# A change to a kernel

A Trainium2 kernel in raw Bass. Each change is traced through the code before it is run; then its result is given, and at the end why.

## The inputs

From the reference program:

~~~python
kernel_name = 'mk_xattn_ffn_d1_seqx_r8_d8a6bd'
~~~

The reference program's inputs, by name, type and shape:

~~~text
x: float32 [4, 512, 128]
ctx_1024: float32 [4, 154, 128]
mask_SxS2_ik0: int32 [512, 154]
L0_xattn_Wq: float32 [128, 128]
L0_xattn_bq: float32 [128]
L0_xattn_Wk: float32 [128, 128]
L0_xattn_bk: float32 [128]
L0_xattn_Wv: float32 [128, 128]
L0_xattn_bv: float32 [128]
L0_xattn_Wo: float32 [128, 128]
L0_xattn_bo: float32 [128]
L0_ffn_Wg: float32 [128, 16]
L0_ffn_W1: float32 [16, 128, 256]
L0_ffn_b1: float32 [16, 256]
L0_ffn_W11: float32 [16, 128, 256]
L0_ffn_b11: float32 [16, 256]
L0_ffn_W2: float32 [16, 256, 128]
L0_ffn_b2: float32 [16, 128]
L0_ffn_Ws1: float32 [128, 512]
L0_ffn_bs1: float32 [512]
L0_ffn_Ws11: float32 [128, 512]
L0_ffn_bs11: float32 [512]
L0_ffn_Ws2: float32 [512, 128]
L0_ffn_bs2: float32 [128]
~~~

## The kernel

This version passes the check below. Parts that the changes do not touch are left out, as marked.

~~~python
from contextlib import ExitStack
import concourse.bass as bass
from concourse import mybir
ALU = mybir.AluOpType
ACT = mybir.ActivationFunctionType
AX = mybir.AxisListType
F32 = mybir.dt.float32
F32R = mybir.dt.float32r
BF16 = mybir.dt.bfloat16
I32 = mybir.dt.int32
U32 = mybir.dt.uint32
P = 128
B, S, D = 4, 512, 128
NH, DK = 16, 8
SK = 154
SKP = 160
NG, HG = 4, 4
# ... lines 18 to 20 left out
QT = S // P
# ... lines 22 to 58 left out
class Chain:
    def __init__(self, eng, sem):
        self.eng, self.sem, self.base, self.i, self.per, self.k = eng, sem, 0, 0, 0, 0
    def then(self, ins):
        self.k += 1
        ins.then_inc(self.sem, 1)
        self.eng.wait_ge(self.sem, self.i * self.per + (self.base + self.k))
# ... lines 66 to 70 left out
def reach(eng, sem, i, per, k):
    if isinstance(i, int) and i * per + k <= 0:
        return
    eng.wait_ge(sem, i * per + k)
def first_of(i):
    return isinstance(i, int) and i == 0
def block_of(n):
    return 4 * GROUPS[n // 4] + n % 4
def rung(n):
    return sum(block_of(i) >= NE for i in range(n))
def build(nc, x, ctx_t, wq, wk, wv, wo, mask_q, mask_k, bias_cols, bv_rows, bo_rows, bs_rows, wg,
          w_shared, w_up, w_down, consts, out):
    stack = ExitStack()
    with stack:
        def sb(name, shape, dt=F32):
            return stack.enter_context(nc.sbuf_tensor(name, shape, dt))
        def sem(name):
            return stack.enter_context(nc.semaphore(name))
        slot_dram = nc.dram_tensor("slot_rows", (SLOTS, XW), F32, kind="Internal").ap()
        result_dram = nc.dram_tensor("result_rows", (SLOTS + 2 * TOK, D), F32, kind="Internal").ap()
        w_dram = nc.dram_tensor("w_biased", (NE, P, WU), F32, kind="Internal").ap()
        cst = sb("cst", [P, C_END])
        vec = sb("vec", [P, V_END])
        xs = sb("xs", [P, NT, D])
        x_hi, x_lo = sb("x_hi", [P, TOK], F32R), sb("x_lo", [P, TOK], F32R)
        bn, mv = sb("bn", [P, NT, 6]), sb("mv", [P, NT, 2])
        std, rstd, nmr = sb("std", [P, NT]), sb("rstd", [P, NT]), sb("nmr", [P, NT])
        xr = [sb(f"xr{k}", [P, NT, XW]) for k in range(2)]
        lg, top, one1, one2, scr2 = (sb(n, [P, NT, NE]) for n in ("lg", "top", "one1", "one2", "scr2"))
        m1, m2, mi, g1, g2, ex = (sb(n, [P, NT]) for n in ("m1", "m2", "mi", "g1", "g2", "ex"))
        sel = sb("sel", [P, NT, NE], BF16)
        cum, nb, thr = (sb(n, [P, B + 1, NE]) for n in ("cum", "nb", "thr"))
        end, delta, q_new, q_jump = (sb(n, [P, B, NE]) for n in ("end", "delta", "q_new", "q_jump"))
        q_last, q_step = sb("q_last", [P, B + 1, NE]), sb("q_step", [P, NE])
        rank, piece = sb("rank", [P, QT, NE]), sb("piece", [P, QT, NE])
        scr, past = sb("scr", [P, NE, NE]), sb("past", [P, B, NE])
        te_part, te_one, te_col = sb("te_part", [P, B]), sb("te_one", [P, B + 1]), sb("te_col", [P, 1])
        slot_f, slot = sb("slot_f", [P, 2, NT]), sb("slot", [P, 2, NT], U32)
# ... lines 109 to 114 stand in the diff
        up_b, one_b = sb("up_b", [P, P], BF16), sb("one_b", [P, P], BF16)
        w = sb("w", [P, 2, 2, 2 * H], F32R)
        wd = sb("wd", [P, NE, 2 * D])
        wr = sb("wr", [P, NE, WU])
        y_b = sb("y_b", [P, 2, D])
        attention = ExitStack()
        def sa(name, shape, dt=F32):
            return attention.enter_context(nc.sbuf_tensor(name, shape, dt))
        bor, row_nan = sa("bor", [P, D]), sa("row_nan", [P, QT])
        row_any, row_inv = sa("row_any", [P, QT]), sa("row_inv", [P, QT])
        wo_s, bvr, ctx_s = sa("wo_s", [P, D]), sa("bvr", [P, D]), sa("ctx_s", [P, B, CW])
        identb = sa("identb", [P, P], BF16)
        mq_b, mk_b = sa("mq_b", [P, QT, SK], BF16), sa("mk_b", [P, S], BF16)
        wq_hi, wq_lo = sa("wq_hi", [P, NG * P], F32R), sa("wq_lo", [P, NG * P], F32R)
        wk_hi, wk_lo = sa("wk_hi", [P, NG * P], F32R), sa("wk_lo", [P, NG * P], F32R)
        wv_hi, wv_lo = sa("wv_hi", [P, D], F32R), sa("wv_lo", [P, D], F32R)
        mbq, mbk = sa("mbq", [P, NG]), sa("mbk", [P, NG])
        mpad = sa("mpad", [P, 2, QT, P])
        vx, vl = sa("vx", [P, NH, 32]), sa("vl", [P, NG, HG, 32])
        c_hi, c_lo = sa("c_hi", [P, CW], F32R), sa("c_lo", [P, CW], F32R)
        k_part, k_stack = sa("k_part", [P, 2, SKP], F32R), sa("k_stack", [P, 2, SKP])
        ks, ksl = sa("ks", [P, NH, SKP], F32R), sa("ksl", [P, NG, HG, 32], F32R)
        v_all = sa("v_all", [P, 2, D])
        q_part, qs = sa("q_part", [P, 2, S], F32R), sa("qs", [P, NG, S], F32R)
        setup = ExitStack()
        def ss(name, shape, dt=F32):
            return setup.enter_context(nc.sbuf_tensor(name, shape, dt))
        wq_raw, wk_raw, wv_raw = ss("wq_raw", [P, NG * P]), ss("wk_raw", [P, NG * P]), ss("wv_raw", [P, D])
        mq_raw, mk_raw = ss("mq_raw", [P, QT, SK], I32), ss("mk_raw", [P, S], I32)
        setup.close()
        pf = sa("pf", [P, RP, S])
        o_s = sa("o_s", [P, S])
        rinv = sa("rinv", [P, QT, HG])
        on = sa("on", [P, QT, D])
        attention.close()
        te = sb("te", [1, TILES], I32)
        xg = sb("xg", [P, 2, 4, XW])
        wu = sb("wu", [P, RW, WU])
        x_t = sb("x_t", [P, 2, 4 * P])
        gate, dest = sb("gate", [P, TILES]), sb("dest", [P, TILES], U32)
        e_s, e_h = sb("e_s", [P, 2, H]), sb("e_h", [P, RH, H])
        yo = sb("yo", [P, 4, D])
        xo = sb("xo", [P, NT, 2, D])
        f_s, f_h = sb("f_s", [P, 2, S]), sb("f_h", [P, RF, S])
        ps = stack.enter_context(nc.psum_tensor("ps", [P, 8, 512], F32))
        Q_, M_, KS_, ST_, O_, T_ = 0, 1, 2, 4, 6, 7
        AB_, SUM_ = 2, (0, 6)
        TX_, A_, B_, Y_ = 0, 2, 4, 6
        (ld_x, ld_c, ld_w, ld_m, ld_ctx, ld_b, zeroed, dve_step, cleared, scanned, consts_done, whi_done, ln_var, ln_std, ln_step, normed, turned_mm, turned_hi, turned_lo, lgt_mm,
         xn_done, xt_done, xhi_done, xlo_done, ctx_hi_done, ctx_split, k_mm,
         k_part_done, k_stack_done, ks_done, ksl_done, v_mm, v_done, rinv_done, vx_done, vl_done, q_mm,
         q_part_done, qs_done, smax_mm, max_done, mt_mm, qmax_done, st_mm, exp_done, pv_mm, os_done, ot_mm,
         on_done, ont_mm, ont_done, x1_mm, x1_done, w_split, lg_done, ex_in, ex_done, copied, sel_done,
         rank_mm, rank_read, slots_done, sent, tile_known, te_summed, te_mm, a_mm, b_mm, silu_done, h_done, w2_mm,
         x2_done, tx_mm, xgt_done, meta_done, gate_mm, lin_mm, esilu_done, eh_done,
         ey_mm, yo_done, out_done, stored, ld_wk, ld_wq, ld_xr, ld_cr, ld_wr, pool_cleared, bias_done, wlo_done, scaled, biased, w_kept, y_summed, ld_d) = (sem(n) for n in (
            "ld_x ld_c ld_w ld_m ld_ctx ld_b zeroed dve_step cleared scanned "
            "consts_done whi_done ln_var ln_std ln_step normed turned_mm turned_hi turned_lo lgt_mm "
            "xn_done xt_done xhi_done xlo_done ctx_hi_done ctx_split k_mm k_part_done "
            "k_stack_done ks_done ksl_done v_mm v_done rinv_done vx_done vl_done q_mm q_part_done qs_done smax_mm "
            "max_done mt_mm qmax_done st_mm exp_done pv_mm os_done ot_mm on_done ont_mm ont_done x1_mm x1_done "
            "w_split lg_done ex_in ex_done copied sel_done rank_mm rank_read slots_done sent tile_known te_summed te_mm a_mm b_mm "
            "silu_done h_done w2_mm x2_done tx_mm xgt_done meta_done "
            "gate_mm lin_mm esilu_done eh_done ey_mm yo_done out_done stored ld_wk ld_wq ld_xr ld_cr ld_wr pool_cleared bias_done wlo_done scaled biased w_kept y_summed ld_d").split())
        ld_f = [sem(f"ld_f{par}") for par in range(2)]
        ld_g = [sem(f"ld_g{par}") for par in range(2)]
        ld_u = [sem(f"ld_u{r}") for r in range(RW)]
        ld_r = [sem(f"ld_r{c}") for c in range(B)]
        returned = [sem(f"returned{r}") for r in range(4)]
        ident = cst[:, C_ID:C_ID + P]
        def up_weights(n):
            e = block_of(n)
            return wr[:, e, :] if e < NE else wu[:, rung(n) % RW, :]
        block = stack.enter_context(nc.Block())
        @block.sync
        def _(sp):
            sp.dma_start(xs[:, 0:QT, :], x[:, 0:QT, :]).then_inc(ld_x, 16)
            sp.dma_start(cst[:, :], consts).then_inc(ld_c, 16)
            sp.dma_start(wk_raw[:, :], wk).then_inc(ld_wk, 16)
            sp.dma_start(wq_raw[:, :], wq).then_inc(ld_wq, 16)
            sp.dma_start(vec[:, :], bias_cols).then_inc(ld_c, 16)
            sp.dma_start(ctx_s[:, 0:1, :], ctx_t[:, 0:1, :]).then_inc(ld_ctx, 16)
            sp.dma_start(mq_raw[:, :, :], mask_q).then_inc(ld_m, 16)
            sp.dma_start(mk_raw[:, :], mask_k).then_inc(ld_m, 16)
            for dst, src in ((wv_raw, wv), (bvr, bv_rows), (wg_s, wg)):
                sp.dma_start(dst[:, :], src).then_inc(ld_w, 16)
            sp.dma_start(xs[:, QT:NT, :], x[:, QT:NT, :]).then_inc(ld_xr, 16)
            sp.dma_start(ctx_s[:, 1:B, :], ctx_t[:, 1:B, :]).then_inc(ld_cr, 16)
            for dst, src in ((bor, bo_rows), (wo_s, wo)):
                sp.dma_start(dst[:, :], src).then_inc(ld_wr, 16)
            for e in range(2):
                sp.dma_start(w_raw[:, e, :], w_shared[e, :, :]).then_inc(ld_f[e], 16)
            sp.dma_start(bsr[:, :], bs_rows).then_inc(ld_b, 16)
            sp.dma_start(wd[:, :, :], w_down.rearrange("e p n -> p e n")).then_inc(ld_d, 16)
            sp.dma_start(wr[:, :, :], w_up.rearrange("e p n -> p e n")).then_inc(ld_d, 16)
            sp.wait_ge(pool_cleared, 1)
            sp.dma_start(slot_dram.rearrange("(p a s) n -> p a (s n)", p=P, s=FILL),
                         zero[:, :].unsqueeze(1).to_broadcast([P, TILES // FILL, FILL * XW])).then_inc(zeroed, 16)
            rows = slot_dram.rearrange("(g j p) n -> g p j n", p=P, j=4)
            def load_rows(g):
# ... lines 215 to 219 left out
            def load_weights(d):
                n = block_of(ring[d])
                e = sp.value_load(te[0:1, n:n + 1], min_val=0, max_val=NE - 1)
                if d >= RW:
                    sp.wait_ge(yo_done, ring[d - RW] + 1)
                sp.dma_start(wu[:, d % RW, :], w_dram[bass.ds(e, 1), :, :].rearrange("a p n -> (a p) n")
                             ).then_inc(ld_u[d % RW], 16)
            sp.wait_ge(biased, NG)
            sp.dma_start(w_dram.rearrange("e p n -> p e n"), wr[:, :, :]).then_inc(w_kept, 16)
            sp.wait_ge(w_kept, 16)
# ... lines 230 to 247 left out
            for c in range(B):
                sp.wait_ge(out_done, c + 1)
                sp.dma_start(out[:, QT * c:QT * c + QT, :], xs[:, QT * c:QT * c + QT, :]).then_inc(stored, 16)
            sp.wait_ge(zeroed, 16)
            sp.wait_ge(stored, 16 * B)
        @block.vector
        def _(dve):
# ... lines 255 to 266 left out
            def scales(count, cols):
                dve.wait_ge(ln_std, count)
                link(dve.reciprocal(rstd[:, cols], std[:, cols]))
                dve.scalar_tensor_tensor(out=nmr[:, cols], in0=mv[:, cols, 0], scalar=-1.0, in1=rstd[:, cols],
                                         op0=ALU.mult, op1=ALU.mult).then_inc(scaled, 1)
            def norm_block(c):
                for t in range(QT):
                    last = dve.tensor_scalar(xn_b[:, t, :], xs[:, t, :], rstd[:, t:t + 1], nmr[:, t:t + 1],
                                             ALU.mult, ALU.add)
                last.then_inc(xn_done, 1)
# ... lines 277 to 298 left out
            def batch_low(b, nb):
                reach(dve, turned_hi, b, 1, nb + 1)
                tok = bass.ds((b + nb) * S, S)
                dve.tensor_tensor(x_lo[:, tok], ps[:, T_, :], x_hi[:, tok].bitcast(F32), ALU.subtract).then_inc(turned_lo, 1)
# ... lines 303 to 307 left out
            def largest(b, of, m, one):
                tiles = slice(QT * b, QT * b + QT)
                link(dve.tensor_reduce(four(m, b), of[:, tiles, :], AX.X, ALU.max))
                link(dve.tensor_tensor(one[:, tiles, :], of[:, tiles, :], four_rows(m, b), ALU.is_equal))
            def first_of_largest(b, one):
                tiles = slice(QT * b, QT * b + QT)
# ... lines 314 to 316 left out
            def read_logits(b):
                tiles = slice(QT * b, QT * b + QT)
# ... lines 319 to 322 left out
            def pick(b, step):
                tiles = slice(QT * b, QT * b + QT)
# ... lines 325 to 335 left out
                else:
                    dve.tensor_tensor(sel[:, tiles, :], one1[:, tiles, :], one2[:, tiles, :], ALU.add).then_inc(sel_done, 1)
                    dve.tensor_tensor(four(m2, b), four(m2, b), four(m1, b), ALU.subtract).then_inc(ex_in, 1)
            def gates(b):
# ... lines 340 to 342 left out
                tiles = slice(QT * b, QT * b + QT)
# ... lines 344 to 347 left out
            def slots(b, step):
                tiles = slice(QT * b, QT * b + QT)
# ... lines 350 to 359 left out
                elif step == 2:
                    link(dve.tensor_tensor(delta[:, b, :], nb[:, b + 1, :], nb[:, b, :], ALU.subtract))
                    dve.tensor_tensor_scan(end[:, b, :], delta[:, b, :], zero[:, 0:NE],
                                           end[:, b - 1, NE - 1:NE] if b else float(NE), ALU.add, ALU.add).then_inc(scanned, 1)
                    dve.wait_ge(rank_read, b + 1)
                    link(dve.tensor_tensor(piece[:, :, :], rank[:, :, :], per_row(thr[:, b, :]), ALU.is_ge))
                    dve.wait_ge(scanned, b + 1)
                    link(dve.tensor_tensor(q_new[:, b, :], end[:, b, :], nb[:, b + 1, :], ALU.subtract))
                elif step == 3:
                    link(dve.tensor_tensor(q_jump[:, b, :], q_new[:, b, :], q_last[:, b, :], ALU.subtract))
                    link(dve.tensor_tensor(piece[:, :, :], piece[:, :, :], per_row(q_jump[:, b, :]), ALU.mult))
                    link(dve.tensor_tensor(piece[:, :, :], piece[:, :, :], per_row(q_last[:, b, :]), ALU.add))
                    link(dve.scalar_tensor_tensor(out=rank[:, :, :], in0=piece[:, :, :], scalar=float(P),
                                                  in1=rank[:, :, :], op0=ALU.mult, op1=ALU.add))
                else:
                    for k, one in enumerate((one1, one2)):
                        link(dve.tensor_tensor(scr2[:, tiles, :], one[:, tiles, :], rank[:, :, :], ALU.mult))
                        link(dve.tensor_reduce(slot_f[:, k, tiles], scr2[:, tiles, :], AX.X, ALU.add))
                    dve.tensor_copy(slot[:, :, tiles], slot_f[:, :, tiles]).then_inc(slots_done, 1)
            def next_blocks(b):
                dve.tensor_scalar(thr[:, b + 1, :], nb[:, b + 1, :], float(P), None, ALU.mult)
                link(dve.scalar_tensor_tensor(out=q_step[:, :], in0=delta[:, b, :], scalar=0.0, in1=q_jump[:, b, :],
                                              op0=ALU.is_gt, op1=ALU.mult))
                link(dve.tensor_tensor(q_last[:, b + 1, :], q_last[:, b, :], q_step[:, :], ALU.add))
            def tile_experts():
                link(dve.tensor_scalar(past[:, :, :], end[:, :, :], cst[:, C_ROW:C_ROW + 1], None, ALU.is_le))
                link(dve.tensor_reduce(te_part[:, :], past[:, :, :], AX.X, ALU.add))
                link(dve.scalar_tensor_tensor(out=te_one[:, 0:B], in0=past[:, :, NE - 1], scalar=-float(NE), in1=te_part[:, :],
                                              op0=ALU.mult, op1=ALU.add))
                dve.tensor_reduce(te_col[:, :], te_one[:, :], AX.X, ALU.add).then_inc(te_summed, 1)
            def low_block(c):
                dve.wait_ge(xhi_done, c + 1)
                dve.tensor_tensor(x_lo[:, c * S:(c + 1) * S], ps[:, T_, :],
                                  x_hi[:, c * S:(c + 1) * S].bitcast(F32), ALU.subtract).then_inc(xlo_done, 1)
            dve.memset(mpad[:, :, :, :], 0.0)
            for v, first in ((cum, 0), (nb, 1), (thr, P)):
# ... lines 396 to 406 stand in the diff
            dve.tensor_scalar(mbk[:, :], vec[:, V_BK:V_BK + NG], cst[:, C_MK:C_MK + 1], None, ALU.mult)
            dve.tensor_scalar(mbq[:, :], vec[:, V_BQ:V_BQ + NG], cst[:, C_MQ:C_MQ + 1], None,
                              ALU.mult).then_inc(bias_done, 1)
            dve.tensor_copy(identb[:, :], ident)
            low_block(0)
            def masks():
                dve.wait_ge(ld_m, 32)
                for dst, src in ((mq_b[:, :, :], mq_raw[:, :, :]), (mk_b[:, :], mk_raw[:, :])):
                    last = dve.tensor_scalar(dst, src, 0.0, MASKED, ALU.is_equal, ALU.mult)
                last.then_inc(consts_done, 1)
                low = 96 + HG
                for i in range(2):
                    dve.memset(mpad[:, i, :, low + SK - P:low + SK - P + 1], MASKED)
                    dve.tensor_scalar(mpad[:, i, :, low:low + SK - P], mq_raw[:, :, P:SK], 0.0, MASKED, ALU.is_equal,
                                      ALU.mult)
            def other_lows():
                dve.wait_ge(whi_done, 4)
                for hi, lo, raw in ((wv_hi[:, :], wv_lo[:, :], wv_raw[:, :]),
                                    (wg_hl[:, 0:NE], wg_hl[:, NE:2 * NE], wg_s[:, :])):
                    last = dve.tensor_tensor(lo, raw, hi.bitcast(F32), ALU.subtract)
                last.then_inc(wlo_done, 1)
            def routing_constants():
                dve.tensor_copy(up_b[:, :], cst[:, C_UP:C_UP + P])
                dve.tensor_copy(q_last[:, 0, :], cst[:, C_TILE:C_TILE + NE])
                dve.tensor_copy(te_one[:, B:B + 1], cst[:, C_FIRST:C_FIRST + 1])
                dve.memset(one_b[:, :], 1.0)
                for k in range(2):
                    dve.tensor_copy(xr[k][:, :, D + 1:D + 2], cst[:, C_DEST + NT * k:C_DEST + NT * k + NT].unsqueeze(2))
            def empty_rows():
                link(dve.tensor_reduce(row_nan[:, :], mq_b[:, :, :], AX.X, ALU.max))
                link(dve.tensor_scalar(row_any[:, :], row_nan[:, :], 0.0, None, ALU.is_equal))
                link(dve.reciprocal(row_inv[:, :], row_any[:, :]))
                link(dve.tensor_tensor(row_nan[:, :], row_any[:, :], row_inv[:, :], ALU.mult))
                link(dve.tensor_scalar(row_nan[:, :], row_nan[:, :], -1.0, None, ALU.add))
            def add_bias(q):
                rows = xs[:, :, :].rearrange("p (b q) d -> p b q d", q=QT)[:, :, q, :]
# ... lines 443 to 445 left out
            def key_stack(b, m):
                reach(dve, k_part_done, b, 4, m + 1)
                reach(dve, ks_done, b, 16, 4 * m - 4)
                dve.scalar_tensor_tensor(out=k_stack[:, m % 2, :], in0=ps[:, Q_, 0:SKP],
                                         scalar=vec[:, V_BK + m % 4:V_BK + m % 4 + 1], in1=k_part[:, m % 2, :].bitcast(F32),
                                         op0=ALU.add, op1=ALU.subtract).then_inc(k_stack_done, 1)
            def q_stack(b, m):
                reach(dve, q_part_done, b, 4, m + 1)
                reach(dve, st_mm, b, 20, 5 * m + 5 - 20)
                dve.scalar_tensor_tensor(out=qs[:, m % 4, :], in0=ps[:, Q_, :],
                                         scalar=vec[:, V_BQ + m % 4:V_BQ + m % 4 + 1], in1=q_part[:, m % 2, :].bitcast(F32),
                                         op0=ALU.add, op1=ALU.subtract).then_inc(qs_done, 1)
# ... lines 458 to 484 left out
            def add_biases(i):
                rows = wr[:, 4 * i:4 * i + 4, WB:WB + D]
                dve.tensor_tensor(rows, rows, bsr[:, :].unsqueeze(1).to_broadcast([P, 4, D]), ALU.add).then_inc(biased, 1)
            def batch(b):
                last = b == B - 1
                for g in range(NG):
# ... lines 491 to 493 left out
                    if b == 0 and g == 1:
                        scales(2, slice(QT, NT))
                    if next1:
                        row_max(b, g + 1, 1)
                    if b == 0 and g == 0:
                        dve.wait_ge(ld_xr, 16)
# ... lines 500 to 519 left out
                    if b == 0 and g == 3:
                        dve.wait_ge(ld_wr, 32)
# ... lines 522 to 561 left out
                    if b == 1:
                        if g == 0:
                            dve.wait_ge(ld_b, 16)
                            dve.wait_ge(ld_d, 32)
# ... lines 566 to 635 left out
            def meta(g):
                dve.wait_ge(ld_g[g % 2], 16 * (g // 2) + 16)
                cols = slice(4 * g, 4 * g + 4)
# ... lines 639 to 642 left out
            def hidden(n):
                dve.wait_ge(lin_mm, n + 1)
                if n >= RH:
                    dve.wait_ge(ey_mm, n - RH + 1)
                for c in range(2):
                    dve.wait_ge(esilu_done, 2 * n + c + 1)
                    cols = slice(P * c, P * c + P)
                    dve.scalar_tensor_tensor(out=e_h[:, n % RH, cols], in0=ps[:, B_ + n % 2, cols],
                                             scalar=up_weights(n)[:, 2 * H + 2 + c:2 * H + 3 + c], in1=e_s[:, n % 2, cols],
                                             op0=ALU.add, op1=ALU.mult).then_inc(eh_done, 1)
            def result(n):
                dve.wait_ge(ey_mm, n + 1)
# ... lines 655 to 657 left out
                dve.tensor_tensor(y_b[:, n % 2, :], ps[:, Y_ + n % 2, 0:D], up_weights(n)[:, WB:WB + D],
                                  ALU.add).then_inc(y_summed, 1)
                dve.wait_ge(y_summed, n + 1)
                dve.tensor_scalar(yo[:, n % 4, :], y_b[:, n % 2, :], gate[:, n:n + 1], None,
                                  ALU.mult).then_inc(yo_done, 1)
# ... lines 663 to 670 left out
            for c in range(B):
# ... lines 672 to 674 left out
                dve.tensor_tensor(rows, rows, xo[:, QT * c:QT * c + QT, 1, :], ALU.add).then_inc(out_done, 1)
        @block.gpsimd
        def _(pool):
# ... lines 678 to 688 left out
            def context_low(b):
                pool.wait_ge(ctx_hi_done, b + 1)
                pool.tensor_tensor(c_lo[:, :], ctx_s[:, b, :], c_hi[:, :].bitcast(F32), ALU.subtract).then_inc(ctx_split, 1)
            def values(b, m):
                reach(pool, v_done, b, 1, m // 4 + 1)
                reach(pool, pv_mm, b, 20, 5 * m + 5 - 20)
                cols = slice(32 * (m % 4), 32 * (m % 4) + 32)
                pool.tensor_copy(vx[:, HG * (m % 4):HG * (m % 4) + HG, 0:DK],
                                 v_all[:, 0, cols].rearrange("p (h d) -> p h d", d=DK)).then_inc(vx_done, 1)
                pool.tensor_tensor(vl[:, m % 4, :, 0:DK],
                                   v_all[:, 1, cols].rearrange("p (j d) -> p j d", d=DK),
                                   cst[:, C_QUAD:C_QUAD + HG].unsqueeze(2).to_broadcast([P, HG, DK]),
                                   ALU.mult).then_inc(vl_done, 1)
            def split_weights(e):
                pool.wait_ge(ld_f[e], 16)
                pool.tensor_copy(w[:, e, 0, :], w_raw[:, e, 0:2 * H]).then_inc(w_split, 1)
                pool.wait_ge(w_split, 2 * e + 1)
                pool.tensor_tensor(w[:, e, 1, :], w_raw[:, e, 0:2 * H], w[:, e, 0, :].bitcast(F32), ALU.subtract).then_inc(w_split, 1)
            def send(c, pairs):
                pool.wait_ge(slots_done, c + 1)
                pool.wait_ge(copied, c + 1)
                for i in pairs:
                    t, k = QT * c + i // 2, i % 2
                    pool.indirect_dma_start(out=slot_dram[:, :],
                                            out_offset=bass.IndirectOffsetOnAxis(ap=slot[:, k, t:t + 1], axis=0),
                                            in_=xr[k][:, t, :], in_offset=None).then_inc(sent, 16)
            def batch(b):
                last = b == B - 1
                for g in range(NG):
                    if not last or g + 2 < NG:
                        key_stacks(b, g + 2)
                    if not last or g + 1 < NG:
                        values(b, g + 1)
                    if g == 1 and b < B - 1:
                        context_low(b + 1)
                    if g and b >= 2:
# ... lines 725 to 734 stand in the diff
            context_low(0)
            key_stacks(0, 0)
            key_stacks(0, 1)
            pool.wait_ge(cleared, 1)
            values(0, 0)
            split_weights(0)
            split_weights(1)
            for b in range(B):
                batch(b)
            send(B - 2, range(2 * QT))
            send(B - 1, range(2 * QT))
            for n in range(RUN):
                pool.wait_ge(yo_done, n + 1)
                pool.indirect_dma_start(out=result_dram[:, :],
                                        out_offset=bass.IndirectOffsetOnAxis(ap=dest[:, n:n + 1], axis=0),
                                        in_=yo[:, n % 4, :], in_offset=None).then_inc(returned[n % 4], 16)
        @block.scalar
        def _(act):
            def std_dev(cols):
                act.activation(std[:, cols], mv[:, cols, 1], ACT.Sqrt, bias=cst[:, C_EPS:C_EPS + 1]).then_inc(ln_std, 1)
            def batch_std(b, nb):
                reach(act, ln_var, b, 1, nb + 3)
                std_dev(slice(0, QT))
            def batch_high(b, nb):
                reach(act, turned_mm, b, 1, nb + 1)
                act.activation(x_hi[:, bass.ds((b + nb) * S, S)], ps[:, T_, :], ACT.Copy).then_inc(turned_hi, 1)
            def copy_rows(b, nb):
                for k in range(2):
                    last = act.activation(xr[k][:, bass.ds((b + nb) * QT, QT), 0:D], xn_b[:, :, :], ACT.Copy)
                last.then_inc(copied, 1)
            def gate_exp(b):
                act.wait_ge(ex_in, b + 1)
                act.activation(ex[:, QT * b:QT * b + QT], m2[:, QT * b:QT * b + QT], ACT.Exp).then_inc(ex_done, 1)
            def norm_rows(c):
                act.wait_ge(scaled, 2)
                act.wait_ge(xt_done, c)
                for q in range(QT):
                    t = QT * c + q
                    last = act.activation(xn_b[:, q, :], xs[:, t, :], ACT.Identity, bias=nmr[:, t:t + 1],
                                          scale=rstd[:, t:t + 1])
                last.then_inc(xn_done, 1)
# ... lines 776 to 786 stand in the diff
            def k_hi(b, m):
                reach(act, k_mm, b, 4, m + 1)
                reach(act, k_stack_done, b, 4, m - 1)
                act.activation(k_part[:, m % 2, :], ps[:, Q_, 0:SKP], ACT.Identity, bias=mbk[:, m % 4:m % 4 + 1],
                               scale=cst[:, C_MK:C_MK + 1]).then_inc(k_part_done, 1)
            def q_hi(b, m):
                reach(act, q_mm, b, 4, m + 1)
                reach(act, qs_done, b, 4, m - 1)
                act.activation(q_part[:, m % 2, :], ps[:, Q_, :], ACT.Identity, bias=mbq[:, m % 4:m % 4 + 1],
                               scale=cst[:, C_MQ:C_MQ + 1]).then_inc(q_part_done, 1)
            def q_max_rows(b, m):
                reach(act, mt_mm, b, 4, m + 1)
                act.activation(qs[96:128, m % 4, :], ps[96:128, M_, :], ACT.Copy).then_inc(qmax_done, 1)
            def exponent(b, g, t):
                n = 5 * g + t
                reach(act, st_mm, b, 20, n + 1)
                reach(act, pv_mm, b, 20, n + 1 - RP)
                act.activation(pf[:, n % RP, :], ps[:, ST_ + n % 2, :], ACT.Exp, scale=DK ** -0.5).then_inc(exp_done, 1)
            def context_high(b, nb):
                reach(act, k_mm, b, 4, 4 * nb)
                reach(act, v_mm, b, 1, nb)
                act.activation(c_hi[:, :], ctx_s[:, bass.ds(b + nb, 1), :].rearrange("p a n -> p (a n)"),
                               ACT.Copy).then_inc(ctx_hi_done, 1)
            def outputs(b, g):
                reach(act, pv_mm, b, 20, 5 * g + 5)
                reach(act, ot_mm, b, 4, g)
                act.activation(o_s[:, :], ps[:, O_, :], ACT.Copy).then_inc(os_done, 1)
            def turned_outputs(b, nb):
                reach(act, ont_mm, b, 1, nb + 1)
                reach(act, x1_mm, b, 1, nb)
                act.activation(on_t[:, :], ps[:, T_, :], ACT.Copy).then_inc(ont_done, 1)
            def batch(b):
                last = b == B - 1
                for g in range(NG):
# ... lines 821 to 830 left out
                        norm_rows(1)
                    if g == 1 and b:
                        turned_outputs(b, -1)
                    exponent(b, g, 2)
                    if g == 1 and not last:
                        if b == 0:
                            act.wait_ge(ld_cr, 16)
                        context_high(b, 1)
                    if b == 0 and g:
                        high_block(g)
                    exponent(b, g, 3)
                    if g == 2 and b:
                        batch_high(b, -1)
                    if next2:
                        q_hi(b, g + 2)
                    if next1:
                        q_max_rows(b, g + 1)
                    exponent(b, g, 4)
                    if b == 0 and g == 0:
                        act.wait_ge(ln_var, 2)
                        std_dev(slice(QT, NT))
                    if b == 0 and g in (1, 2):
                        norm_rows(g + 1)
                    if g == 3 and last:
                        gate_exp(b - 1)
                    if g == 2 and b:
                        copy_rows(b, -1)
                    if g == 1 and b:
                        batch_std(b, -1)
            context_high(0, 0)
            act.wait_ge(ld_w, 48)
            for hi, raw in ((wv_hi[:, :], wv_raw), (wg_hl[:, 0:NE], wg_s)):
                act.activation(hi, raw[:, :], ACT.Copy).then_inc(whi_done, 1)
            high_block(0)
# ... lines 865 to 870 stand in the diff
            for b in range(B):
                batch(b)
            def silu(k):
                u = k % 4
                act.wait_ge(a_mm, k + 1)
                reach(act, h_done, 0, 0, k - 1)
                act.activation(f_s[:, k % 2, :], ps[:, AB_ + 2 * (k % 2), :], ACT.Silu,
                               bias=vec[:, V_B1 + u:V_B1 + u + 1]).then_inc(silu_done, 1)
            outputs(B - 1, NG - 1)
            silu(0)
            turned_outputs(B - 1, 0)
            silu(1)
            silu(2)
            silu(3)
            batch_std(B - 1, 0)
            silu(4)
            batch_high(B - 1, 0)
            silu(5)
            copy_rows(B - 1, 0)
            silu(6)
            silu(7)
            gate_exp(B - 1)
            for k in range(8, 16):
                silu(k)
            def x_group(g):
                act.wait_ge(tx_mm, g + 1)
                if g >= 2:
                    act.wait_ge(lin_mm, 4 * (g - 1))
                act.activation(x_t[:, g % 2, :], ps[:, TX_ + g % 2, :], ACT.Copy).then_inc(xgt_done, 1)
            def silu_tile(n):
                act.wait_ge(gate_mm, n + 1)
                for c in range(2):
                    if n >= 2:
                        act.wait_ge(eh_done, 2 * (n - 2) + c + 1)
                    cols = slice(P * c, P * c + P)
                    act.activation(e_s[:, n % 2, cols], ps[:, A_ + n % 2, cols], ACT.Silu,
                                   bias=up_weights(n)[:, 2 * H + c:2 * H + c + 1]).then_inc(esilu_done, 1)
            x_group(0)
            for n in range(RUN):
                silu_tile(n)
                if n % 4 == 1 and n // 4 + 1 < TILES // 4:
                    x_group(n // 4 + 1)
        @block.tensor
        def _(pe):
            def split_mm(out_ap, w_hi_ap, w_lo_ap, m_hi_ap, m_lo_ap, start=True, stop=True):
                pe.matmul(out_ap, w_hi_ap, m_hi_ap, start=start, stop=False)
                pe.matmul(out_ap, w_hi_ap, m_lo_ap, start=False, stop=False)
                return pe.matmul(out_ap, w_lo_ap, m_hi_ap, start=False, stop=stop)
            def turn_block(c):
                pe.wait_ge(xn_done, c + 1)
                if c >= 2:
                    pe.wait_ge(on_done, c - 1)
# ... lines 923 to 928 stand in the diff
                reach(pe, qs_done, b, 4, m)
                w = slice(P * (m % 4), P * (m % 4) + P)
                split_mm(ps[:, Q_, 0:SKP], wk_hi[:, w], wk_lo[:, w], c_hi[:, 0:SKP], c_lo[:, 0:SKP]).then_inc(k_mm, 1)
            def queries(b, m):
                reach(pe, k_stack_done, b, 4, m + 1)
                if b == 0 and m >= NG:
                    pe.wait_ge(xlo_done, m // 4 + 1)
                tok = bass.ds(b * S + m // 4 * S, S)
                w = slice(P * (m % 4), P * (m % 4) + P)
                split_mm(ps[:, Q_, :], wq_hi[:, w], wq_lo[:, w], x_hi[:, tok], x_lo[:, tok]).then_inc(q_mm, 1)
            def values(b, nb):
                reach(pe, qmax_done, b, 4, 4 * nb)
                reach(pe, lg_done, b, 1, nb - 1)
                for a, w in enumerate((slice(0, P), slice(SKP, SKP + P))):
                    last = split_mm(ps[:, M_, D * a:D * a + D], c_hi[:, w], c_lo[:, w], wv_hi[:, :], wv_lo[:, :])
                last.then_inc(v_mm, 1)
            def score_rows(b, m, q):
                reach(pe, qs_done, b, 4, m + 1)
                reach(pe, ks_done, b, 16, 4 * m + 4)
                for a in range(2):
                    reach(pe, max_done, b, 32, 8 * m + 2 * q + a - 1)
                    o = ps[:, KS_ + a, 0:2 * SK].rearrange("p (c k) -> p c k", c=2)
                    h = HG * (m % 4) + 2 * a
                    pe.matmul(o, identb[:, :], mq_b[:, q:q + 1, :].to_broadcast([P, 2, SK]), start=True, stop=False)
                    pe.matmul(o, qs[0:96, m % 4, P * q:P * q + P], ks[0:96, h:h + 2, 0:SK],
                              start=False, stop=True).then_inc(smax_mm, 1)
            def turn_max(b, m):
                reach(pe, max_done, b, 32, 8 * m + 8)
                reach(pe, qmax_done, b, 4, m)
                reach(pe, v_done, b, 1, m // 4 + 1)
                if m % 4 == 0:
                    reach(pe, lg_done, b, 1, m // 4 - 1)
                if m % 4 == 1:
                    reach(pe, rank_read, b, 1, m // 4 - 1)
# ... lines 963 to 965 left out
            def scores(b, m, t):
                n, g = 5 * m + t, m % 4
                reach(pe, exp_done, b, 20, n - 1)
                o = ps[:, ST_ + n % 2, :]
# ... lines 970 to 977 left out
            def weighted(b, m, t):
                n, g = 5 * m + t, m % 4
                reach(pe, exp_done, b, 20, 5 * m + (1, 5, 5, 5, 5)[t])
                if t == 0:
# ... lines 982 to 984 left out
                    last = pe.matmul(ps[:, O_, :], vl[:, g, :, :], pf[:, n % RP, :], start=True, stop=False,
# ... lines 986 to 1046 left out
            def batch(b):
                last = b == B - 1
                for g in range(NG):
# ... lines 1050 to 1056 left out
                        rank_rows(b - 2)
                    if g == 3 and not last:
                        values(b, 1)
                    if g == 1 and b:
                        turn_batch(b, -1)
                    if b == 0 and g >= 2:
                        turn_block(g)
                    scores(b, g, 3)
                    if next1:
                        score_rows(b, g + 1, 2)
                    if b == 0 and g == 1:
                        turn_block(g)
                    if g == 1 and b:
                        project(b, -1)
                    if g == 2 and b:
                        turn_normed(b, -1)
                    scores(b, g, 4)
                    if next1:
                        score_rows(b, g + 1, 3)
                    if next2:
                        queries(b, g + 2)
                    if next1:
                        turn_max(b, g + 1)
                    weighted(b, g, 0)
                    if last and g == 3:
                        rank_rows(b - 1)
                    if g or b:
                        turn_out(b, g - 1)
                    if next1:
                        scores(b, g + 1, 0)
                        scores(b, g + 1, 1)
                    for t in range(1, 5):
                        weighted(b, g, t)
                    if next2:
# ... lines 1091 to 1101 stand in the diff
            score_rows(0, 0, 1)
            queries(0, 1)
            score_rows(0, 0, 2)
            pe.wait_ge(wlo_done, 1)
            values(0, 0)
            score_rows(0, 0, 3)
            turn_max(0, 0)
            scores(0, 0, 0)
            scores(0, 0, 1)
            score_rows(0, 1, 0)
            for b in range(B):
                batch(b)
            def first(k):
                reach(pe, silu_done, 0, 0, k - 1)
                reach(pe, h_done, 0, 0, k - 1)
                e, u, tok = k % 4 // 2, k % 2, slice(k // 4 * S, k // 4 * S + S)
                for m, done in ((0, a_mm), (1, b_mm)):
                    cols = slice(H * m + P * u, H * m + P * u + P)
                    split_mm(ps[:, AB_ + 2 * (k % 2) + m, :], w[:, e, 0, cols], w[:, e, 1, cols], x_hi[:, tok],
                             x_lo[:, tok]).then_inc(done, 1)
            def second(c, tiles):
                pe.wait_ge(h_done, 4 * c + 4)
                reach(pe, x2_done, 0, 0, c - 1)
                for q in tiles:
                    for u in range(4):
                        last = pe.matmul(ps[:, SUM_[c % 2], P * q:P * q + P],
                                         f_h[:, (4 * c + u) % RF, P * q:P * q + P],
                                         w_raw[:, u // 2, 2 * H + P * (u % 2):2 * H + P * (u % 2) + P],
                                         start=u == 0, stop=u == 3)
                last.then_inc(w2_mm, 1)
            def tile_row():
                pe.wait_ge(te_summed, 1)
                pe.matmul(ps[:, M_, 0:TILES], te_col[:, :].to_broadcast([P, P]), ident[:, 0:TILES], start=True,
                          stop=True).then_inc(te_mm, 1)
# ... lines 1136 to 1175 left out
            def up(n):
# ... lines 1177 to 1182 left out
                if n >= 2:
                    pe.wait_ge(esilu_done, 2 * (n - 1))
# ... lines 1185 to 1187 left out
                last.then_inc(gate_mm, 1)
                if n >= 2:
                    pe.wait_ge(eh_done, 2 * (n - 1))
# ... lines 1191 to 1193 left out
                last.then_inc(lin_mm, 1)
            def down(n, e):
                pe.wait_ge(eh_done, 2 * n + 2)
                if n >= 2:
                    pe.wait_ge(yo_done, n - 1)
# ... lines 1199 to 1203 left out
                last.then_inc(ey_mm, 1)
# ... lines 1205 to 1208 left out
            pe.wait_ge(ld_d, 32)
# ... lines 1210 to 1296 left out
~~~

## The check

Each version is built for the chip and then run in the instruction-level simulator with its race detector on. The run must end, and the outputs must be finite and agree with the reference within bounds. A version can fail by a data race, a semaphore race, a deadlock, NaN or inf, wrong values, a read of memory that it has not written, or a refusal by the build. The simulator fills memory that was never written with NaN and refuses most reads of bytes that still belong to an earlier tile.

## Change 1, to the kernel above

~~~diff
--- before.py
+++ after.py
@@ -109,6 +109,7 @@
         on_t = sb("on_t", [P, S])
         xn_b = on_t[:, :].rearrange("p (q d) -> p q d", q=QT)
         zero = sb("zero", [P, FILL * XW])
+        table_in = sb("table_in", [P, 1])
         bsr = sb("bsr", [P, D])
         wg_s, wg_hl = sb("wg_s", [P, NE]), sb("wg_hl", [P, 2 * NE], F32R)
         w_raw = sb("w_raw", [P, 2, WE])
@@ -396,11 +397,10 @@
                 dve.memset(v[:, 0, :], float(first))
             dve.wait_ge(ld_x, 16)
             block_statistics(0).then_inc(ln_var, 1)
+            scales(1, slice(0, QT))
+            dve.wait_ge(scaled, 1)
+            norm_block(0)
             for count, (hi, lo, raw) in enumerate(((wk_hi, wk_lo, wk_raw), (wq_hi, wq_lo, wq_raw))):
-                if count:
-                    scales(1, slice(0, QT))
-                    dve.wait_ge(scaled, 1)
-                    norm_block(0)
                 dve.wait_ge(whi_done, count + 1)
                 dve.tensor_tensor(lo[:, :], raw[:, :], hi[:, :].bitcast(F32), ALU.subtract)
             dve.wait_ge(ld_c, 32)
@@ -725,10 +725,10 @@
                         if g == 1 and b == 2:
                             pool.wait_ge(zeroed, 16)
                         send(b - 2, range(3 * g - 3, min(3 * g, 2 * QT)))
+            pool.memset(zero[:, :], 0.0).then_inc(pool_cleared, 1)
             pool.memset(vx[:, :, :], 0.0)
-            pool.memset(vl[:, :, :, :], 0.0)
-            pool.memset(zero[:, :], 0.0).then_inc(pool_cleared, 1)
-            pool.wait_ge(pool_cleared, 1)
+            pool.memset(vl[:, :, :, :], 0.0).then_inc(pool_cleared, 1)
+            pool.wait_ge(pool_cleared, 2)
             pool.wait_ge(ld_c, 32)
             pool.memset(vx[:, :, DK:DK + 1], 1.0)
             pool.tensor_copy(vl[:, :, :, DK:DK + 1], cst[:, C_QUAD:C_QUAD + HG].unsqueeze(1).unsqueeze(3).to_broadcast([P, NG, HG, 1])).then_inc(cleared, 1)
@@ -776,11 +776,13 @@
             def high_block(c):
                 act.wait_ge(xt_done, c + 1)
                 act.activation(x_hi[:, c * S:(c + 1) * S], ps[:, T_, :], ACT.Copy).then_inc(xhi_done, 1)
-            act.wait_ge(ld_wk, 16)
-            act.activation(wk_hi[:, :], wk_raw[:, :], ACT.Copy).then_inc(whi_done, 1)
+            act.wait_ge(pool_cleared, 1)
+            act.activation(table_in[:, :], zero[:, 0:1], ACT.Sqrt)
             act.wait_ge(ld_c, 32)
             act.wait_ge(ln_var, 1)
             std_dev(slice(0, QT))
+            act.wait_ge(ld_wk, 16)
+            act.activation(wk_hi[:, :], wk_raw[:, :], ACT.Copy).then_inc(whi_done, 1)
             act.wait_ge(ld_wq, 16)
             act.activation(wq_hi[:, :], wq_raw[:, :], ACT.Copy).then_inc(whi_done, 1)
             act.wait_ge(ld_ctx, 16)
@@ -865,6 +867,7 @@
             act.wait_ge(bias_done, 1)
             k_hi(0, 0)
             q_hi(0, 0)
+            act.activation(table_in[:, :], zero[:, 0:1], ACT.Exp)
             k_hi(0, 1)
             q_hi(0, 1)
             q_max_rows(0, 0)
@@ -923,6 +926,11 @@
                 for q in range(QT):
                     last = pe.transpose(ps[:, T_, P * q:P * q + P], xn_b[:, q, :], ident)
                 last.then_inc(xt_done, 1)
+            def keep_clock(count):
+                for i in range(count):
+                    pe.matmul(ps[:, ST_, 0:P], zero[:, 0:P], zero[:, P:2 * P], start=True, stop=True)
+            pe.wait_ge(pool_cleared, 1)
+            keep_clock(14)
             pe.wait_ge(ld_c, 32)
             def keys(b, m):
                 reach(pe, ctx_split, b, 1, m // 4 + 1)
@@ -1091,11 +1099,13 @@
                         score_rows(b, g + 2, 0)
                     if g == 2 and b:
                         logits(b, -1)
+            turn_block(0)
             pe.wait_ge(whi_done, 1)
-            turn_block(0)
             keys(0, 0)
+            keep_clock(3)
             pe.wait_ge(xlo_done, 1)
             queries(0, 0)
+            keep_clock(6)
             pe.wait_ge(consts_done, 1)
             score_rows(0, 0, 0)
             keys(0, 1)
~~~

### Trace

1. Hunks in order.
 - Allocation: adds `table_in` [P,1] F32, 4 bytes of data per partition.
 - DVE setup: `scales(1, ...)`, the `scaled` wait and `norm_block(0)` move from between the two `lo` subtractions to before both. Touches `rstd`, `nmr`, `xn_b`, `xn_done`, `wk_lo`, `wq_lo`.
 - Pool setup: `zero` is cleared first with `pool_cleared` 1; the `vl` memset makes it 2; the Pool wait becomes 2.
 - ACT setup: waits for `pool_cleared` 1, runs a Sqrt into `table_in`, and moves `std_dev(slice(0, QT))` before the `wk_hi` copy.
 - ACT later: an Exp into `table_in` between `q_hi(0, 0)` and `k_hi(0, 1)`.
 - PE: `keep_clock(14)` on bank `ST_` = 4, columns 0:128, from `zero`, after `pool_cleared` 1.
 - PE: `turn_block(0)` moves before `whi_done` 1; `keep_clock(3)` and `keep_clock(6)` are added around `queries(0, 0)`.

2. Space and table writes. `table_in` adds only a small column, so no sum is needed. Its source `zero[:, 0:1]` is written by the Pool memset, and `act.wait_ge(pool_cleared, 1)` precedes the first read. The inputs are 0, so Sqrt gives 0 and Exp gives 1, both finite. Can the two writes of `table_in` collide? `k_hi(0, 0)` lies between them and waits for `k_mm` 1. That comes from `keys`, which follows `turn_block(0)`, which needs `xn_done`, then `ln_std`, which an ACT instruction after the Sqrt increments. ACT is strict FIFO per the Trainium skill's PSUM page, so the second write is ordered. Nothing reads `table_in`.

3. Pool counts. `zero` completes: 1. `vx` has no increment. `vl` completes: 2. Can SP, ACT or PE meet `pool_cleared >= 1` through the `vl` increment before `zero` is done? The Trainium skill's GPSIMD page says each core starts instruction N+1 after finishing its share of N, and an instruction completes when all eight cores are done. `vl` therefore cannot complete before `zero`. The value 1 means `zero` is cleared, and 2 also covers `vx`. The partial memset `vx[:, :, DK:DK + 1]` and the copy into `vl` follow `pool.wait_ge(pool_cleared, 2)`. This closes.

4. Deadlock in the new order? DVE: `block_statistics(0)` gives `ln_var` 1 after `ld_x` 16. `scales(1, ...)` waits for `ln_std` 1. ACT reaches that `std_dev` after `pool_cleared` 1, `ld_c` 32 and `ln_var` 1; none of them needs `whi_done` or `scaled`. DVE then continues: `scaled` 1, `norm_block(0)`, `xn_done` 1. ACT proceeds to `wk_hi` and `wq_hi`, giving `whi_done` 1 and 2, which the loop waits for in that order. PE `turn_block(0)` waits for `xn_done` 1 and skips the `c >= 2` wait. No cycle appears.

5. Statistics and normalisation. ACT reads `mv` after `ln_var` 1 and `cst[:, C_EPS]` after `ld_c` 32. DVE reads `std` after `ln_std` 1. `rstd` goes through `link`, and `nmr` is covered by `dve.wait_ge(scaled, 1)`. `norm_block(0)` reads `xs[:, 0:QT]`, loaded under `ld_x` 16. PE reads `ident` after `ld_c` 32 and `xn_b` after `xn_done` 1. All ordered.

6. `keep_clock`. The operands are `zero[:, 0:P]` and `zero[:, P:2 * P]`, both F32 in SBUF, with a 128-column F32 output of 512 bytes inside one bank. The width `FILL * XW` rests on omitted constants, so whether 256 columns fit cannot be confirmed; `XW` is at least 130 because `xr[k]` is used up to column `D + 2`, so `FILL` of 2 or more suffices. Bank 4 is later written by `scores(0, 0, 0)` on PE, and ACT reads it in `exponent` only after `st_mm`. The dummy matmuls precede those on PE, whose matmuls complete in program order. No other printed setup access uses bank 4. Each dummy has `start=True`, and no accumulation group is open there in setup.

7. Which waits went with the moved DVE block? The subtraction
 `dve.tensor_tensor(lo[:, :], raw[:, :], hi[:, :].bitcast(F32), ALU.subtract)`
 writes `wk_lo` on trip 0 and `wq_lo` on trip 1, and carries no increment. The readers are `keys` through `wk_lo[:, w]` and `queries` through `wq_lo[:, w]`.
 Old order on DVE: `whi_done` 1, write `wk_lo`, `scales`, `norm_block(0)`, `xn_done` 1. PE's `turn_block(0)` waited for `xn_done` 1 before `keys(0, 0)`, so that increment, later on the DVE queue, covered `wk_lo`.
 New order: `norm_block(0)` and `xn_done` 1, then `whi_done` 1, then write `wk_lo`. The increment now precedes the write.

8. Does another wait before `keys(0, 0)` cover `wk_lo`? The PE sequence is `pool_cleared` 1, `ld_c` 32, `xn_done` 1 in `turn_block(0)`, `whi_done` 1, then `keys(0, 0)`.
 - `whi_done` 1 comes from ACT's `wk_hi` copy: it permits DVE to begin the subtraction and says nothing of its end.
 - In `keys`, `reach(pe, ctx_split, 0, 1, 1)` waits for `ctx_split` 1. Pool's `context_low(0)` produces it after `ctx_hi_done` 1. ACT's `context_high(0, 0)` has reaches with `k` = 0, which return at once, and follows `whi_done` 1 and 2 and `ld_ctx`. ACT's only DVE wait on that path is `ln_var` 1, which precedes the subtraction. Pool's path has `pool_cleared` and loads, no DVE increment.
 - `reach(pe, qs_done, 0, 4, 0)` returns at once.
 - The next DVE signals after `wk_lo` are `bias_done` and `xlo_done` 1. PE waits for `xlo_done` 1 only after `keys(0, 0)`, and ACT waits for `bias_done` after `high_block(0)`, off this path.
 So nothing orders the DVE write of `wk_lo` before the third matmul of `split_mm`, `pe.matmul(out_ap, w_lo_ap, m_hi_ap, ...)`. The context path is long and may usually let the write finish, but that is timing, not an ordering.

9. Remaining places. `queries(0, 0)` reads `wq_lo` after `xlo_done` 1, which comes from `low_block(0)` after both loop trips on DVE, so it is covered. `keys(0, 1)` also follows `xlo_done` 1, so its `wk_lo` read is covered. `high_block(0)` and `low_block(0)` keep their `xt_done` and `xhi_done` waits.

10. Weighing. The single fault is the cross-engine read after write on `wk_lo` in `keys(0, 0)`, unordered on every schedule because its covering `xn_done` now precedes the write. The race detector judges ordering rather than luck, so a data race is the forecast; a read of unwritten `wk_lo` would be only a consequence of a bad timing. The omitted `FILL` is a lesser doubt.

Verdict before the run: it fails with a data race (chance of passing: 4 in 100).

### Result

The version failed with a data race.

~~~text
RaceCondition: Single-core race (core 0)
READ(wk_lo) without proper synchronization with prior op WRITE(wk_lo) which is DVE instruction #19, but this READ is only synchronized with DVE instructions through #18.
Prior Instruction I-612 : DVE TensorTensor wait:S[whi_done]>=1 out=[dt.float32r@wk_lo_set:[[512, 128], [1, 512]]] in=[dt.float32@wk_raw_set:[[512, 128], [1, 512]], dt.float32@wk_hi_set:[[512, 128], [1, 512]]] op=AluOpType.subtract 
Current Instruction I-3552 :  PE Matmult out=[dt.float32@ps_set:[[4096, 128], [1, 160]]] in=[dt.float32r@c_hi_set:[[288, 128], [1, 160]], dt.float32r@wk_lo_set:[[512, 128], [1, 128]]] start_tensor_calc=False stop_tensor_calc=True tile_size=(128, 128) tile_position=(0, 0)  update:S[k_mm]++1
~~~

## Trying a fix

Step 8 of the trace found this fault: the message's WRITE(wk_lo), DVE instruction #19 waiting on `whi_done` 1, carries no increment, so PE, synchronized only through #18, reads `wk_lo` unordered in `keys(0, 0)`, the Matmult that increments `k_mm`.

~~~diff
--- before.py
+++ after.py
@@ -182,4 +182,5 @@
         ld_u = [sem(f"ld_u{r}") for r in range(RW)]
         ld_r = [sem(f"ld_r{c}") for c in range(B)]
+        w_low_done = sem("w_low_done")
         returned = [sem(f"returned{r}") for r in range(4)]
         ident = cst[:, C_ID:C_ID + P]
@@ -403,5 +404,5 @@
             for count, (hi, lo, raw) in enumerate(((wk_hi, wk_lo, wk_raw), (wq_hi, wq_lo, wq_raw))):
                 dve.wait_ge(whi_done, count + 1)
-                dve.tensor_tensor(lo[:, :], raw[:, :], hi[:, :].bitcast(F32), ALU.subtract)
+                dve.tensor_tensor(lo[:, :], raw[:, :], hi[:, :].bitcast(F32), ALU.subtract).then_inc(w_low_done, 1)
             dve.wait_ge(ld_c, 32)
             dve.tensor_scalar(mbk[:, :], vec[:, V_BK:V_BK + NG], cst[:, C_MK:C_MK + 1], None, ALU.mult)
@@ -1102,4 +1103,5 @@
             turn_block(0)
             pe.wait_ge(whi_done, 1)
+            pe.wait_ge(w_low_done, 1)
             keys(0, 0)
             keep_clock(3)
~~~

The first increment of `w_low_done` follows the write of `wk_lo`, and PE waits for it before `keys(0, 0)`. The second increment follows the first on DVE, so the count stays sound. DVE reaches the write without needing `keys`, so no cycle forms. `wq_lo` remains covered by `xlo_done`. One semaphore is added; the remaining risk is a fault in the left-out lines that the first race hid. Chance of passing: 88 in 100.

The patched version passed the check.

The run confirms that the patched version passes the simulator's check; it was not run on a chip. The patch cures the fault with a real DVE-to-PE edge. The kept `pe.wait_ge(whi_done, 1)` adds no order, since the DVE write already waits for that count. The new wait also holds back the first two matmuls of `keys(0, 0)`, which do not read `wk_lo`. No other printed place needs mending.

## Why change 1 failed

The deciding rule comes from the Trainium skill's overview: engines run in parallel and are ordered only by semaphores, so a wait covers a write only when its increment follows that write. Before the change, `norm_block(0)` ran on the loop's second trip, after the write of `wk_lo`, and its `xn_done` protected the read. A chip could read stale `wk_lo` and spoil the keys; whether its timing would do so was not run.

The trace in hindsight. Steps 7 and 8 decided it and hold: step 7 found that the moved `xn_done` no longer covers `wk_lo`, and step 8 found no other DVE wait before `keys(0, 0)`. Step 6 left the width of `zero` open because `FILL` is not printed; the patched version keeps `keep_clock` unchanged and passes, so its operands are in bounds for the build and simulator. Step 5 relied on `link` and `block_statistics`, whose bodies are left out. The read of unwritten `wk_lo` that step 10 named as a possible consequence did not show. No second fault appeared.

To carry over. When a block that ends in an increment is moved ahead of a write, check each reader on another engine that relied on that increment to cover the write. A wait on the producer of that write's input does not cover its output.
